# A change to a kernel

A Trainium2 kernel in raw Bass. Each change is traced through the code before it is run; then its result is given, and at the end why.

## The inputs

The reference program's inputs, by name, type and shape:

~~~text
L0_attn_x: float32 [2, 2048, 256]
L0_attn_Wq: float32 [256, 256]
L0_attn_bq: float32 [256]
L0_attn_Wk: float32 [256, 256]
L0_attn_bk: float32 [256]
L0_attn_Wv: float32 [256, 256]
L0_attn_bv: float32 [256]
L0_attn_Wo: float32 [256, 256]
L0_attn_bo: float32 [256]
L0_ffn_w1: float32 [8, 256, 128]
L0_ffn_b1: float32 [8, 128]
L0_ffn_w2: float32 [8, 128, 256]
L0_ffn_b2: float32 [8, 256]
L0_ffn_centroids: float32 [8, 256]
L0_ffn_w_route: float32 [8, 256]
L0_c: float32 [2, 256]
L0_wmod: float32 [256, 1536]
~~~

## The kernel

This version passes the check below. Parts that the changes do not touch are left out, as marked.

~~~python
import math
import concourse.bass as bass
from concourse import mybir
from contextlib import ExitStack
F32 = mybir.dt.float32
F32R = mybir.dt.float32r
ALU = mybir.AluOpType
ACT = mybir.ActivationFunctionType
AXX = mybir.AxisListType.X
P = 128
LN_EPS = 1e-5
DEN_EPS = 1e-6
NORM_EPS2 = 1e-24
GATE_MIN = 0.25
class Unit:
    def __init__(self, it, h, n_units, per_batch):
        self.it, self.h, self.n_units, self.per_batch = it, h, n_units, per_batch
    def plus(self, d):
        k = self.h + d
        return Unit(self.it + k // 2 if k // 2 else self.it, k % 2, self.n_units, self.per_batch)
    def __bool__(self):
        return not isinstance(self.it, int) or 0 <= 2 * self.it + self.h < self.n_units
    def nth(self, i):
        return isinstance(self.it, int) and 2 * self.it + self.h == i
    def count(self, n=1, c=0):
        return self.it * (2 * n) + (self.h * n + c)
    def tile(self, t):
        return self.it * 4 + (2 * self.h + t)
    def batch(self):
        return self.it // (self.per_batch // 2)
def wait(eng, sem, value):
    if isinstance(value, int) and value <= 0:
# ... lines 33 to 42 stand in the diff
    S, E = x.shape
    B = cT.shape[1]
    NE, _, HID = w1.shape
    NC = E // P
    NT = S // P
    NU = NT // 2
    UPB = NU // B
# ... lines 50 to 54 left out
    with ctx:
        def sb(name, shape, dt=F32):
            return ctx.enter_context(nc.sbuf_tensor(name, shape, dt))
        def skip(name, n_bytes):
            sb(name, [P, n_bytes // 4])
        def sem(name):
            return ctx.enter_context(nc.semaphore(name))
        def unit(u):
            return Unit(u // 2, u % 2, NU, UPB)
# ... lines 64 to 71 left out
        x_sb = sb("x_sb", [P, NT, E])
        q_sb = sb("q_sb", [P, NT, E])
        ident = sb("ident", [P, P])
        ones_r = sb("ones_r", [P, P], F32R)
        ones_f = ones_r[:, :].bitcast(F32)
# ... lines 77 to 86 left out
        early = sb("early", [P, NC * 6 * E])
        wmod_sb = early[:, :].rearrange("p (c n) -> p c n", c=NC)
        qz = early[:, 0:2 * E].rearrange("p (t e) -> p t e", t=2)
        wv_sb = early[:, 2 * E:4 * E].rearrange("p (c n) -> p c n", c=NC)
        kv_b = early[:, 4 * E:5 * E].rearrange("p (c n) -> p c n", c=NC)
# ... lines 92 to 99 stand in the diff
        mod_row = sb("mod_row", [P, B, 5, E])
        hid_pair = sb("hid_pair", [P, 2, NP * 4 * P], F32R)
# ... lines 102 to 130 stand in the diff
        w2_raw = w_raw[:, NE:2 * NE, :]
# ... lines 132 to 136 left out
        b2_r = sb("b2_r", [P, E], F32R)
# ... lines 138 to 142 left out
        SLOTS = 4
# ... lines 144 to 149 left out
        nat = sb("nat", [P, SLOTS, 2, E])
        nat_e = sb("nat_e", [P, 2, E])
        tr_f = sb("tr_f", [P, 2, NC, 2 * P])
        skip("ahead_of_tr", 192)
        tr_hi = sb("tr_hi", [P, 3, NC, 2 * P], F32R)
        tr_lo = sb("tr_lo", [P, 3, NC, 2 * P], F32R)
# ... lines 156 to 162 stand in the diff
        z = sb("z", [P, 2, NH])
# ... lines 164 to 173 left out
        gT_f = sb("gT_f", [4 * NE, 2, 2 * P])
        gT_r = sb("gT_r", [P, 2, 2 * P], F32R)
        bank = [ctx.enter_context(nc.psum_tensor(f"bank{i}", [P, 512], F32)) for i in range(8)]
# ... lines 177 to 182 stand in the diff
        scratch = bank[1][:, 2 * P + 8 * NE:]
        logit, second_of, g_sel = (
            scratch[:, 2 * i * NE:2 * (i + 1) * NE].rearrange("p (t e) -> p t e", t=2) for i in range(3))
        d_c = sem("d_c"); d_wmod = [sem(f"d_wmod{k}") for k in range(3)]; d_qk = [sem(f"d_qk{c}") for c in range(NC)]
# ... lines 187 to 199 left out
        w_hi_done = sem("w_hi_done"); w_hi_end = sem("w_hi_end"); w_ready = sem("w_ready")
# ... lines 201 to 211 stand in the diff
        e_st = sem("e_st"); e_stats = sem("e_stats"); e_eps = sem("e_eps"); e_pow = sem("e_pow")
# ... lines 213 to 223 left out
        def wait_alone(eng, met, on, value):
            wait(eng, on, value)
            if not isinstance(value, int):
                eng.sem_inc(met, 1)
# ... lines 228 to 233 left out
        def gated(p):
# ... lines 235 to 242 stand in the diff
            return any(u.nth(j) for j in range(2, 5))
        def weight_rows(i, part):
            if isinstance(i, int) and i >= NE:
                return w2_parts[part][:, i - NE:i - NE + 1, :]
            return w1_parts[part][:, bass.ds(i, 1), :]
        def slot_of(u):
            return u.count() % SLOTS
        def rstd_call(u):
# ... lines 251 to 261 stand in the diff
            return bank[1] if u.nth(0) else bank[0]
# ... lines 263 to 269 left out
        def _(sp):
# ... lines 271 to 276 left out
            def load_wmod(k):
                cols_k = slice(k * 2 * E, (k + 1) * 2 * E)
                sp.dma_start(wmod_sb[:, :, cols_k], wmod_chunks[:, :, cols_k]).then_inc(d_wmod[k], 16)
            load_x(0, 0)
            load_wmod(0)
            for c in range(NC):
# ... lines 283 to 288 stand in the diff
            load_x(1, 1)
            sp.dma_start(w1_raw[:, 0, :, :], w1[:, 0:P, :].rearrange("e p j -> p e j")).then_inc(d_w, 16)
# ... lines 291 to 299 stand in the diff
            sp.dma_start(mod_row[:, :, 4, :], mod_dram[:, 4, :].partition_broadcast(P)).then_inc(bo_got, 16)
            sp.wait_ge(modrow_step, 5)
            for g, k in enumerate(MOD_ROWS):
                sp.dma_start(mod_dram[:, k, :], mod_of[32 * g:32 * g + B, :]).then_inc(mod_put, 16)
# ... lines 304 to 309 stand in the diff
                             x_sb[:, bass.ds(u.tile(0), 2), :]).then_inc(y_out[u.h], 16)
            def put_gates(u):
                wait(sp, e_gT, u.count(1, 1))
                sp.dma_start(g_dram[u.h, :, :], gT_f[0:NE, u.h, :]).then_inc(g_put, 16)
# ... lines 314 to 336 left out
        def _(pool):
            gp = nc.gpsimd
# ... lines 339 to 348 left out
            pool.wait_ge(const_step, 4)
# ... lines 350 to 356 stand in the diff
                if not eps_made:
                    gp.tensor_scalar(neg_mean[:, of, :], mv[:, of, :, 0], -1.0, None, ALU.mult)
                    gp.tensor_scalar(var_eps[:, of, :], mv[:, of, :, 1], LN_EPS, None, ALU.add).then_inc(eps, 1)
                wait(pool, eps, made)
                gp.tensor_tensor(rstd[:, of, :], var_eps[:, of, :], halves, ALU.pow).then_inc(power, 1)
                wait(pool, power, made)
                gp.tensor_tensor(neg_mr[:, of, :], neg_mean[:, of, :], rstd[:, of, :], ALU.mult).then_inc(done, 1)
            def rstd_a(u, n=1):
                wait(pool, a_stats, u.count(1, n))
                wait(pool, a_xn, u.count(1, n - SLOTS))
# ... lines 367 to 390 stand in the diff
                gp.tensor_tensor(xt, xt, of_batch(mod_row[:, :, 4, :], u.batch()).to_broadcast([P, 2, E]), ALU.add)\
                  .then_inc(a_bo, 1)
            def step_a(u):
                if u.nth(UPB + 6):
# ... lines 395 to 406 stand in the diff
                    make_prod(unit(0))
# ... lines 408 to 513 left out
            for u in range(1, NU):
                step_a(unit(u))
                if u == UPB - 2:
# ... lines 517 to 536 stand in the diff
            ac.activation(bqk_r[0:1, :], bqk_raw[0:1, :], ACT.Copy).then_inc(bqk_ready, 1)
            def normalise(u):
# ... lines 539 to 546 stand in the diff
                wait(act, a_tp, u.count(1, 1))
                if u.plus(-2):
                    wait(act, a_lo, lo_calls(u.plus(-2)))
                tp = bank[5][:, :].rearrange(chunks, c=NC)
                for c in range(NC):
# ... lines 552 to 561 stand in the diff
            def negative_part(u, t):
                wait(act, a_qk, u.count(2, t + 1))
                ac.activation(e_sb[:, t, :], bank[2 + t][:, :], ACT.Relu, scale=-1.0).then_inc(a_neg, 1)
            def exp_qk(u, t):
                wait(act, a_neg, u.count(2, t + 1))
                ac.activation(e_sb[:, t, :], e_sb[:, t, :], ACT.Exp, scale=-1.0).then_inc(a_exp, 1)
            def keep_ksum_kv():
                act.wait_ge(f_ksum, B)
# ... lines 570 to 583 stand in the diff
            def hi_o(u):
# ... lines 585 to 605 left out
            def square(u):
                wait(act, e_h, u.count(1, 1))
                wait(act, e_rn, u.count(1, -1))
                for t in range(2):
                    ac.activation(xn[:, t, :], nat_e[:, t, :], ACT.Square,
                                  accum_out=h_n2[:, u.h, t:t + 1]).then_inc(e_sq, 1)
# ... lines 612 to 624 stand in the diff
                    hi_e(unit(0))
# ... lines 626 to 629 left out
                if u.nth(UPB + 6):
# ... lines 631 to 636 stand in the diff
# ... lines 637 to 647 left out
            for c, (tp_done, hf, hi) in enumerate(((a_tp_first, a_hf_first, a_hi_first), (a_tp, a_hf, a_hi))):
                act.wait_ge(tp_done, 1)
                ac.activation(tr_f[:, 0, c, :], bank[5 + c][:, 0:2 * P], ACT.Identity,
                              bias=mod_col[:, c, 0:1], scale=mod_col[:, 2 + c, 0:1]).then_inc(hf, 1)
# ... lines 652 to 657 stand in the diff
                    ac.activation(b2_t, b2_raw, ACT.Copy).then_inc(b2_split, 1)
                    act.wait_ge(warm_done, 1)
                else:
                    rows = slice(32 * (part - 1), 32 * (part - 1) + NE)
# ... lines 662 to 678 left out
            def step_e(u):
# ... lines 680 to 683 left out
# ... lines 684 to 690 stand in the diff
# ... lines 691 to 726 left out
        def _(pe):
            te = nc.tensor
            def mm3(out_ap, l_hi, l_lo, r_hi, r_lo, start, stop, shared=False):
                te.matmul(out_ap, l_hi, r_hi, start=start, stop=False, skip_group_check=shared)
                te.matmul(out_ap, l_hi, r_lo, start=False, stop=False, skip_group_check=shared)
                return te.matmul(out_ap, l_lo, r_hi, start=False, stop=stop, skip_group_check=shared)
# ... lines 733 to 739 left out
            def tp_first():
                pe.wait_ge(a_xn, 1)
                for c, done in enumerate((a_tp_first, a_tp)):
                    for t in range(2):
                        last = te.transpose(bank[5 + c][:, t * P:(t + 1) * P], nat[:, 0, t, c * P:(c + 1) * P], ident[:, :])
# ... lines 745 to 756 stand in the diff
                    if u.nth(0) and t == 0:
                        pe.wait_ge(a_hi if c else a_hi_first, 1)
                        pe.wait_ge(qk_ready, c + 1)
                        for w in (wqk_hi, wqk_lo):
                            te.matmul(bank[2][:, :], tr_hi[:, 0, c, 0:P], w[:, c, :], start=(c == 0 and w is wqk_hi), stop=False)
# ... lines 762 to 769 stand in the diff
                te.matmul(bank[2 + t][:, :], ones_r[:, :], bqk_r[:, :], start=False, stop=True).then_inc(a_qk, 1)
# ... lines 771 to 776 stand in the diff
                                         k_sb[:, u.h, t, :], start=(first_of_batch and t == 0 and c == 0),
# ... lines 778 to 790 stand in the diff
                    attend(unit(1))
# ... lines 792 to 797 stand in the diff
# ... lines 798 to 808 left out
                if u.plus(-1):
# ... lines 810 to 817 stand in the diff
                for c in range(NC):
                    last = te.matmul(bank[0][:, k * B:(k + 1) * B], wmod_sb[:, c, k * P:(k + 1) * P],
                                     c_silu[:, c, :], start=(c == 0), stop=(c == NC - 1))
# ... lines 821 to 833 stand in the diff
# ... lines 834 to 837 left out
            def sum_centroids():
                pe.wait_ge(cent_sq_ready, 1)
                pe.wait_ge(modcol_ready, 1)
                for c in range(NC):
                    last = te.matmul(bank[0][:, 0:NE], ones_f, cent_sq[:, c, :], start=(c == 0), stop=(c == NC - 1))
# ... lines 843 to 853 stand in the diff
# ... lines 854 to 863 left out
            def attend(u):
# ... lines 865 to 870 left out
                for t in range(2):
                    tok = slice(t * P, (t + 1) * P)
                    to = bank[0][:, t * E:(t + 1) * E]
# ... lines 874 to 882 left out
            def route(u):
# ... lines 884 to 891 left out
            def first(u, p):
# ... lines 893 to 897 left out
                if u.nth(0) and p == 0:
# ... lines 899 to 905 stand in the diff
                    for c in range(NC):
                        last = mm3(to, w1_hi[:, c, e, :], w1_lo[:, c, e, :], tr_hi[:, h, c, :], tr_lo[:, h, c, :],
                                   c == 0, c == NC - 1)
                last.then_inc(e_f1, 1)
            def second(u, p):
# ... lines 911 to 918 left out
                for t in range(2):
                    tok = slice(t * P, (t + 1) * P)
                    to = sums(u, t)
# ... lines 922 to 999 left out
        def _(dve):
# ... lines 1001 to 1029 left out
            def split_a(u):
                h = u.h
# ... lines 1032 to 1037 stand in the diff
            dve.wait_ge(c_exp_ready, 1)
            ve.tensor_scalar(c_den[:, :, :], c_exp[:, :, :], 1.0, None, ALU.add).then_inc(silu_step, 1)
            ve.bn_stats(stats[:, 0, 1, :], x_sb[:, 1, :]).then_inc(a_st, 1)
# ... lines 1041 to 1055 left out
            stats_a(u0.plus(1))
# ... lines 1057 to 1062 stand in the diff
            dve.wait_ge(d_small, 16 * N_SMALL)
            TT(cent_sq[:, :, :], route_raw[:, :, 0:NE], route_raw[:, :, 0:NE], ALU.mult).then_inc(cent_sq_ready, 1)
# ... lines 1065 to 1083 left out
            def mod_rows_read():
                dve.wait_ge(modrow_done, 1)
                ve.tensor_scalar(gate_sign, gates, 0.0, 2.0, ALU.is_ge, ALU.mult).then_inc(modrow_step, 1)
                for g in (2, 3):
                    rows = slice(32 * g, 32 * g + B)
# ... lines 1089 to 1098 left out
            def bias_o():
                dve.wait_ge(modrow_step, 5)
                TT(ga_bo, bo_raw, mod_of[0:B, :], ALU.mult).then_inc(bo_ready, 1)
            def feature_map(u, t):
                h = u.h
# ... lines 1104 to 1150 stand in the diff
                by_chunk = product[:, :].rearrange(chunks, c=NC)
                TT(by_chunk, by_chunk, mod_row[:, b:b + 1, 0, :].to_broadcast([P, NC, E]), ALU.mult).then_inc(f_m_read, 1)
# ... lines 1153 to 1259 left out
            def step_e(u):
# ... lines 1261 to 1303 left out
                if u and not at_end(u):
# ... lines 1305 to 1314 stand in the diff
            def ahead_of_norm(u):
# ... lines 1316 to 1318 left out
            def step_a(u):
# ... lines 1320 to 1323 left out
                if any(u.nth(j) for j in range(UPB + 5, UPB + 8)):
# ... lines 1325 to 1336 stand in the diff
                    add_attention(unit(1))
# ... lines 1338 to 1348 stand in the diff
                if u.nth(UPB + 4):
# ... lines 1350 to 1356 left out
                    modulate_e(unit(0))
# ... lines 1358 to 1365 stand in the diff
                    mod_rows_clip()
# ... lines 1367 to 1381 left out
def kernel(**inputs):
# ... lines 1383 to 1386 left out
    B, S, E = a["attn_x"].shape
    route = np.concatenate([a["ffn_centroids"].T, a["ffn_w_route"].T], axis=1)
# ... lines 1389 to 1396 stand in the diff
        "b2": np.concatenate([a["ffn_b2"], a["ffn_b2"]]),
# ... lines 1398 to 1410 left out
~~~

## The check

Each version is built for the chip and then run in the instruction-level simulator with its race detector on. The run must end, and the outputs must be finite and agree with the reference within bounds. A version can fail by a data race, a semaphore race, a deadlock, NaN or inf, wrong values, a read of memory that it has not written, or a refusal by the build. The simulator fills memory that was never written with NaN and refuses most reads of bytes that still belong to an earlier tile.

## Change 1, to the kernel above

~~~diff
--- before.py
+++ after.py
@@ -33,10 +33,10 @@
         return
     eng.wait_ge(sem, value)
 HALVES = (0, 64)
-WARM = (24, 6)
+WARM = 24
 N_SMALL = 3
 MOD_ROWS = (0, 3, 1, 2)
-IN_HALVES = 8
+PLAIN = 3
 SINGLE_POWERS = 8
 BO_STEPS = (6, 8, 8, 10, 14, 15)
 def adaln_block(nc, x, wqkvT, rows, cols, woT, w1, w2, b2, cT, wmod, out):
@@ -92,8 +92,9 @@
         kv_m = early[:, 5 * E:6 * E].rearrange("p (c n) -> p c n", c=NC)
         n_prod = 2 * NH * (D + 1)
         prod = early[:, 6 * E:6 * E + n_prod].rearrange("p (k d) -> p k d", d=D + 1)
-        xk_sb = early[:, 6 * E + n_prod:6 * E + n_prod + NC * NC * (P + B)].rearrange(
-            "p (c k n) -> p c k n", c=NC, k=NC)
+        xk_sb = early[:, 6 * E + n_prod:6 * E + n_prod + NC * E].rearrange("p (c n) -> p c n", c=NC)
+        last_scaled_row = early[:, 0:2 * E]
+        wv_first = early[:, 4 * E:6 * E].rearrange("p (c n) -> p c n", c=NC)
         Z_AHEAD = 5
         z_ahead = early[:, 11 * E - Z_AHEAD * 2 * NH:11 * E].rearrange("p (u t h) -> p u t h", u=Z_AHEAD, t=2)
         mod_col = sb("mod_col", [P, 4, B])
@@ -102,29 +103,30 @@
         hid_hi, hid_lo = (hid_pair[:, i, :].rearrange("p (s j n) -> p s j n", s=NP, j=2) for i in range(2))
         setup_r = hid_pair[:, :, :].rearrange("p i n -> p (i n)")
         n_qk = NC * 2 * E
-        wqk_hi, wqk_lo = (setup_r[:, i * n_qk:(i + 1) * n_qk].rearrange("p (c n) -> p c n", c=NC) for i in range(2))
-        wqk_raw = q_sb[:, 0:NC * 2, :].rearrange("p (c k) e -> p c (k e)", c=NC)
+        wqk_parts = [setup_r[:, i * n_qk:(i + 1) * n_qk].rearrange("p (c n) -> p c n", c=NC) for i in range(4)]
+        wqk_hi, wqk_lo = wqk_parts[0:2]
+        fold_parts = [wqk_parts[2:4], wqk_parts[0:2]]
+        wqk_raw = q_sb[:, 12:12 + NC * 2, :].rearrange("p (c k) e -> p c (k e)", c=NC)
         m_hi = sb("m_hi", [P, B, NC, E], F32R)
         m_lo = sb("m_lo", [P, B, NC, E], F32R)
         skip("ahead_of_qz", 64)
         qz_hi = sb("qz_hi", [P, NC, E], F32R)
         qz_lo = sb("qz_lo", [P, NC, E], F32R)
         hid_g = sb("hid_g", [P, 2, 2, 2 * P])
-        k_sum = hid_g
+        last_row = hid_g[:, :, :, :].rearrange("p s j n -> p (s j n)")[:, 0:3 * E]
         g_bc = sb("g_bc", [P, NP, 2, 2 * P])
         setup_f = g_bc[:, :, :, :].rearrange("p s j n -> p (s j n)")
         bqk_raw, bo_raw = setup_f[0:33, 0:2 * E], setup_f[0:B, 2 * E:3 * E]
         b2_raw = setup_f[0:NE, 3 * E:4 * E]
         mod_of = setup_f[:, 4 * E:5 * E]
-        bqk_t = setup_r[0:33, 2 * n_qk:2 * n_qk + 2 * E]
-        b2_t = setup_r[0:NE, 2 * n_qk + 2 * E:2 * n_qk + 3 * E]
+        b2_t = setup_f[0:NE, 5 * E:6 * E].bitcast(F32R)
+        bqk_t = setup_f[0:33, 6 * E:8 * E].bitcast(F32R)
         gate_sign, gate_abs, gate_size = (q_sb[0:64, 8 + k, :] for k in range(3))
         skip("ahead_of_bqk", 128)
         bqk_r = sb("bqk_r", [P, 2 * E], F32R)
         cols_sb = sb("cols_sb", [P, NC * 2 * NE + NC + NE])
         route_raw = cols_sb[:, 0:NC * 2 * NE].rearrange("p (c n) -> p c n", c=NC)
-        bv_sb = cols_sb[:, NC * 2 * NE:NC * 2 * NE + NC]
-        b1_sb = cols_sb[:, NC * 2 * NE + NC:]
+        b1_sb = cols_sb[:, NC * 2 * NE:NC * 2 * NE + NE]
         wo_sb = sb("wo_sb", [P, NC, E])
         w_raw = q_sb[:, NT - 2 * NE:NT, :]
         w1_raw = w_raw[:, 0:NE, :].rearrange("p (c g) (k j) -> p c (g k) j", c=NC, k=E // HID)
@@ -156,7 +158,7 @@
         e_sb = sb("e_sb", [P, 2, 2 * E])
         k_sb = sb("k_sb", [P, 2, 2, E])
         y_g = k_sb[:, 1, :, :]
-        bv_all = sb("bv_all", [P, NC, B])
+        last_scale = sb("last_scale", [P, NC * B])
         ksum_row = sb("ksum_row", [P, B, E])
         ga_bo = ksum_row[0:B, 0, :]
         den = sb("den", [P, 2, NH])
@@ -177,6 +179,10 @@
         chunks = "p (c n) -> p c n"
         mod_dram = nc.dram_tensor("mod_dram", (B, 5, E), F32, kind="Internal").ap()
         g_dram = nc.dram_tensor("g_dram", (2, NE, 2 * P), F32, kind="Internal").ap()
+        folded = [q_sb[:, 4:4 + NC * 2, :].rearrange("p (c k) e -> p c (k e)", c=NC), tr_f.rearrange("p h c n -> p h (c n)")]
+        c_sum = nat_e[0:B, :, :].rearrange("p t e -> p (t e)")
+        c_hi, c_lo = (m[0:B, 2, :, :].rearrange("p c n -> p (c n)") for m in (tr_hi, tr_lo))
+        cv_sum, bv_raw = gT_f[0:B, 0, :], gT_f[0:B, 1, :]
         xn = bank[7][:, :].rearrange("p (t e) -> p t e", t=2)
         lgT = bank[1][0:4 * NE, 0:2 * P]
         lg = bank[1][:, 2 * P:2 * P + 8 * NE].rearrange("p (t k) -> p t k", t=2)
@@ -201,11 +207,16 @@
         a_bo = sem("a_bo")
         bqk_step = sem("bqk_step"); qk_hi_end = sem("qk_hi_end"); bqk_ready = sem("bqk_ready")
         a_st = sem("a_st"); a_eps = sem("a_eps"); a_stats = sem("a_stats"); a_pow = sem("a_pow"); a_rstd = sem("a_rstd")
+        a_one = sem("a_one"); d_last = sem("d_last"); d_bv = sem("d_bv")
+        c_made = sem("c_made"); c_kept = sem("c_kept"); c_hi_made = sem("c_hi_made"); c_split = sem("c_split"); scale_made = sem("scale_made")
+        scale_kept = sem("scale_kept"); row_scaled = sem("row_scaled"); folded_made = sem("folded_made")
+        fold_hi = sem("fold_hi"); fold_lo = sem("fold_lo"); d_fold = [sem(f"d_fold{b}") for b in range(B)]
+        cv_made = sem("cv_made"); cv_kept = sem("cv_kept"); v_row = sem("v_row"); v_folded = sem("v_folded"); d_vfold = sem("d_vfold")
         a_tp_first = sem("a_tp_first"); a_hf_first = sem("a_hf_first"); a_hi_first = sem("a_hi_first")
-        a_xn = sem("a_xn"); a_tp = sem("a_tp"); a_hf = sem("a_hf"); a_hi = sem("a_hi"); a_hi_end = sem("a_hi_end"); a_lo = sem("a_lo")
+        a_xn = sem("a_xn"); a_tp = sem("a_tp"); a_hf = sem("a_hf"); a_hi = sem("a_hi"); a_lo = sem("a_lo")
         a_qk = sem("a_qk"); a_exp = sem("a_exp"); a_neg = sem("a_neg")
-        a_fm = sem("a_fm"); a_kst = sem("a_kst"); a_kv = sem("a_kv"); f_acc = sem("f_acc"); f_shift = sem("f_shift"); f_kvt = sem("f_kvt"); f_bv = sem("f_bv")
-        f_ksum = sem("f_ksum"); f_ksrow = sem("f_ksrow"); f_step = sem("f_step"); f_kvm = sem("f_kvm")
+        a_fm = sem("a_fm"); a_kv = sem("a_kv"); f_acc = sem("f_acc"); f_kvt = sem("f_kvt")
+        f_ksum = sem("f_ksum"); f_ksrow = sem("f_ksrow"); f_kvm = sem("f_kvm")
         f_m = sem("f_m"); f_m_hi = sem("f_m_hi"); f_m_read = sem("f_m_read"); f_ready = sem("f_ready")
         o_prod = sem("o_prod"); o_den = sem("o_den"); o_z = sem("o_z"); o_qz = sem("o_qz"); o_tp = sem("o_tp")
         o_hi = sem("o_hi"); o_lo = sem("o_lo"); o_y = sem("o_y"); o_x1 = sem("o_x1")
@@ -235,8 +246,10 @@
             return bank[2 + p][:, :] if p == NP - 1 else hid_g[:, p % 2, :, :].rearrange("p j n -> p (j n)")
         def sums(u, t):
             return bank[7 * t][:, 0:E] if u.nth(NU - 1) else bank[6][:, t * E:(t + 1) * E]
-        def cast_late(u):
-            return any(u.nth(j) for j in range(UPB + 1, NU))
+        def plain(u):
+            return any(u.nth(j) for j in range(PLAIN))
+        def weights_of(u):
+            return wqk_parts[0:2] if plain(u) else fold_parts[u.batch()]
         def weights_late(u):
             return any(u.nth(j) for j in range(UPB + 1, UPB + 4))
         def weights_ahead(u):
@@ -251,11 +264,13 @@
             return u if u < SINGLE_POWERS else SINGLE_POWERS + (u - SINGLE_POWERS) // 2
         def lo_calls(u, t=1):
             k = u.count()
-            return 2 * k + t + 1 if k < IN_HALVES else IN_HALVES + k + 1
+            return 2 * k + t + 1 if k < PLAIN else PLAIN + k + 1
         def xk_bank(b):
             return bank[6 if b else 4][:, :]
         def kvt(b, c):
-            return bank[6][:, E + c * P:E + (c + 1) * P] if b else bank[1][:, c * (P + B):(c + 1) * (P + B)]
+            return bank[6][:, E + c * P:E + (c + 1) * P] if b else bank[1][:, c * P:(c + 1) * P]
+        def last_feature(n):
+            return ident[:, P - 1:P].to_broadcast([P, n])
         def z_of(u):
             return next((z_ahead[:, j, :, :] for j in range(Z_AHEAD) if u.nth(j)), z[:, :, :])
         def norm_bank(u):
@@ -283,6 +298,7 @@
                 sp.dma_start(wqk_raw[:, c, :], wqkvT[c * P:(c + 1) * P, 0:2 * E]).then_inc(d_qk[c], 16)
                 if c == 0:
                     load_x(0, 1)
+            sp.dma_start(last_row, wqkvT[E - 1, :].partition_broadcast(P)).then_inc(d_last, 16)
             load_wmod(1)
             load_wmod(2)
             load_x(1, 0)
@@ -291,9 +307,16 @@
             sp.dma_start(w1_raw[:, 1, :, :], w1[:, P:2 * P, :].rearrange("e p j -> p e j")).then_inc(d_w, 16)
             sp.dma_start(w2_raw, w2.rearrange("e p d -> p e d")).then_inc(d_w, 16)
             sp.dma_start(wo_sb[:, :, :], woT.rearrange("(c p) n -> p c n", p=P)).then_inc(d_wo, 16)
+            def put_rows(b):
+                sp.wait_ge(c_split, 1)
+                sp.wait_ge(fold_lo, NC * (b + 1))
+                for to, of in zip(fold_parts[b], (c_hi, c_lo)):
+                    sp.dma_start(to[P - 1:P, 1, :], of[b:b + 1, :]).then_inc(d_fold[b], 16)
             for it in range(2, NU // 2):
                 load_x(it, 0)
                 load_x(it, 1)
+                if it == 2:
+                    put_rows(0)
             sp.wait_ge(bo_ready, 1)
             sp.dma_start(mod_dram[:, 4, :], ga_bo).then_inc(bo_put, 16)
             sp.wait_ge(bo_put, 16)
@@ -304,6 +327,11 @@
             sp.wait_ge(mod_put, 16 * len(MOD_ROWS))
             sp.dma_start(mod_row[:, :, 0:4, :], mod_dram[:, 0:4, :].partition_broadcast(P)).then_inc(mod_got, 16)
             sp.dma_start(wv_sb, wqkvT[:, 2 * E:3 * E].rearrange("(c p) n -> p c n", p=P)).then_inc(d_wv, 16)
+            put_rows(1)
+            sp.wait_ge(cv_kept, 1)
+            sp.wait_ge(v_folded, B)
+            for b, to in enumerate((wv_first, wv_sb)):
+                sp.dma_start(to[P - 1:P, 1, :], cv_sum[b:b + 1, :]).then_inc(d_vfold, 16)
             def store(u):
                 wait(sp, e_y, u.count(1, 1))
                 sp.dma_start(out_tiles[:, bass.ds(u.tile(0), 2), :],
@@ -350,7 +378,10 @@
             gp.affine_select(out=heads, in_=heads, compare_op=ALU.is_ge, fill=0.0,
                              base=D - 1, pattern=[[D, P // D], [0, D]], channel_multiplier=-1)\
               .then_inc(const_ready, 1)
-            gp.memset(k_sum[:, :, :, :], 0.0).then_inc(a_kst, 1)
+            gp.memset(nat[:, PLAIN, :, E - 1:E], 1.0).then_inc(a_one, 1)
+            def one_for_last(u):
+                wait(pool, a_tp, u.count(1, 1))
+                gp.memset(nat[:, slot_of(u), :, E - 1:E], 1.0).then_inc(a_one, 1)
             def make_rstd(made, i, n, eps, power, done, eps_made=False):
                 of = slice(i, i + n)
                 halves = minus_half[:, 0:2 * n].rearrange("p (i t) -> p i t", t=2)
@@ -367,24 +398,23 @@
                 make_rstd(rstd_call(u.count()) + 1, slot_of(u), n, a_eps, a_pow, a_rstd)
             def split_lo(u):
                 h = u.h
-                if cast_late(u):
-                    wait(pool, a_hi_end, u.count(1, 1) - (UPB + 1))
-                else:
-                    wait(pool, a_hi, u.count(1, 1))
+                wait(pool, a_hi, u.count(1, 1))
                 wait(pool, a_qk, u.count(2, -2))
-                for t in range(2) if u.count() < IN_HALVES else (None,):
-                    tok = slice(None) if t is None else slice(t * P, (t + 1) * P)
+                for t in range(2):
+                    tok = slice(t * P, (t + 1) * P)
                     gp.tensor_tensor(tr_lo[:, h, :, tok], tr_f[:, h, :, tok], tr_hi[:, h, :, tok].bitcast(F32),
                                      ALU.subtract).then_inc(a_lo, 1)
+            def low_folded(b, c):
+                pool.wait_ge(fold_hi, NC * b + c + 1)
+                gp.tensor_tensor(fold_parts[b][1][:, c, :], folded[b][:, c, :], fold_parts[b][0][:, c, :].bitcast(F32),
+                                 ALU.subtract).then_inc(fold_lo, 1)
             def split_weights_lo(i):
-                pool.wait_ge(w_hi_end, i + 1)
+                if i < 3 or UPB + 1 <= i <= UPB + 3:
+                    pool.wait_ge(w_hi_end, i + 1 if i < 3 else 3 + i - UPB)
+                else:
+                    pool.wait_ge(w_hi_done, i + 1 - 3 - 3 * (i > UPB + 3))
                 gp.tensor_tensor(weight_rows(i, 1), w_raw[:, i:i + 1, :], weight_rows(i, 0).bitcast(F32), ALU.subtract)\
                   .then_inc(w_ready, 1)
-            def add_ksum(u):
-                b = u.batch()
-                wait(pool, a_fm, u.count(2, 2))
-                wait_alone(pool, met_g, a_kst, u.count(1, 1))
-                gp.tensor_tensor(k_sum[:, b, :, :], k_sum[:, b, :, :], k_sb[:, u.h, :, :], ALU.add).then_inc(a_kst, 1)
             def add_bo(u):
                 wait_alone(pool, met_g, a_xn, u.count(1, 1))
                 xt = x_sb[:, bass.ds(u.tile(0), 2), :]
@@ -395,12 +425,20 @@
                     rstd_e(unit(0))
                 if any(u.nth(j) for j in range(SINGLE_POWERS - 2)):
                     rstd_a(u.plus(2))
-                if u.plus(1):
+                if plain(u):
+                    one_for_last(u)
+                if plain(u.plus(1)):
                     split_lo(u.plus(1))
-                if u.plus(-1):
-                    add_ksum(u.plus(-1))
+                if u.nth(1):
+                    for c in range(NC):
+                        low_folded(0, c)
+                if u.nth(5):
+                    for c in range(NC):
+                        low_folded(1, c)
                 if weights_ahead(u):
                     split_weights_lo(u.count(1, -2))
+                if u.plus(-3):
+                    split_weights_lo(u.count())
                 if u.nth(UPB + 2):
                     pool.wait_ge(f_ksrow, 1)
                     gp.memset(prod[:, :, D:D + 1], DEN_EPS)
@@ -517,20 +555,20 @@
                     normalise_centroids()
             norm_e(u0)
             make_qz(unit(2))
-            add_ksum(unit(NU - 1))
             pipeline(gp, step_e, -1, 6, NU - 6)
         @block.scalar
         def _(act):
             ac = nc.scalar
             act.dma_start(c_sb[:, :, :], cT.rearrange("(c p) b -> p c b", p=P)).then_inc(d_c, 16)
-            act.dma_start(bqk_raw[0:1, :], rows[:, 0:2 * E]).then_inc(d_bias, 16)
+            act.dma_start(bqk_raw[0:B, :], rows[0, 0:2 * E].partition_broadcast(B)).then_inc(d_bias, 16)
             act.dma_start(bqk_raw[32:33, :], rows[:, 0:2 * E]).then_inc(d_bias, 16)
             act.wait_ge(d_c, 16)
             ac.activation(c_exp[:, :, :], c_sb[:, :, :], ACT.Exp, scale=-1.0).then_inc(c_exp_ready, 1)
-            small = [(bo_raw, rows[0, 2 * E:3 * E].partition_broadcast(B)), (cols_sb[:, :], cols), (b2_raw, b2[0:NE, :])]
+            small = [(bo_raw, rows[0, 2 * E:3 * E].partition_broadcast(B)), (cols_sb[:, 0:NC * 2 * NE + NE], cols), (b2_raw, b2[0:NE, :])]
             assert len(small) == N_SMALL
             for to, of in small:
                 act.dma_start(to, of).then_inc(d_small, 16)
+            act.dma_start(bv_raw, rows[0, 3 * E:4 * E].partition_broadcast(B)).then_inc(d_bv, 16)
             act.wait_ge(zero_rows, 1)
             act.wait_ge(d_bias, 32)
             ac.activation(bqk_t[32:33, :], bqk_raw[32:33, :], ACT.Copy).then_inc(bqk_step, 1)
@@ -539,8 +577,9 @@
                 i = slot_of(u)
                 wait(act, a_rstd, rstd_call(u.count()) + 1)
                 wait(act, a_kv, u.count(1, 1 - SLOTS))
+                n = E if plain(u) else E - 1
                 for t in range(2):
-                    last = ac.activation(nat[:, i, t, :], x_sb[:, u.tile(t), :], ACT.Identity,
+                    last = ac.activation(nat[:, i, t, 0:n], x_sb[:, u.tile(t), 0:n], ACT.Identity,
                                          bias=neg_mr[:, i, t:t + 1], scale=rstd[:, i, t:t + 1])
                 last.then_inc(a_xn, 1)
             def modulate(u, b):
@@ -552,10 +591,29 @@
                     last = ac.activation(tr_f[:, u.h, c, :], tp[:, c, :], ACT.Identity,
                                          bias=of_batch(mod_col[:, c, :], b), scale=of_batch(mod_col[:, 2 + c, :], b))
                 last.then_inc(a_hf, 1)
-            def cast_activations(u):
-                wait(act, a_hf, u.count(1, 1))
+            def cast_transposed(u):
+                wait(act, a_tp, u.count(1, 1))
                 wait(act, a_qk, u.count(2, -2))
-                ac.activation(tr_hi[:, u.h, :, :], tr_f[:, u.h, :, :], ACT.Copy).then_inc(a_hi_end, 1)
+                ac.activation(tr_hi[:, u.h, :, :].rearrange("p c n -> p (c n)"), bank[5][:, :], ACT.Copy).then_inc(a_hi, 1)
+            def scale_last_row(b):
+                act.wait_ge(d_last, 16)
+                act.wait_ge(scale_kept, 1)
+                wait(act, folded_made, NC * b)
+                ac.activation(last_scaled_row, last_row[:, 0:2 * E], ACT.Identity,
+                              scale=last_scale[:, b:b + 1]).then_inc(row_scaled, 1)
+            def scale_last_value_row():
+                act.wait_ge(folded_made, NC * B)
+                for b in range(B):
+                    last = ac.activation(last_scaled_row[:, b * E:(b + 1) * E], last_row[:, 2 * E:3 * E], ACT.Identity,
+                                         scale=last_scale[:, b:b + 1])
+                last.then_inc(v_row, 1)
+            def cast_folded(b, c):
+                act.wait_ge(folded_made, NC * b + c + 1)
+                wait(act, a_qk, 2 * PLAIN * b)
+                ac.activation(fold_parts[b][0][:, c, :], folded[b][:, c, :], ACT.Copy).then_inc(fold_hi, 1)
+            def cast_c():
+                act.wait_ge(c_kept, 1)
+                ac.activation(c_hi, c_sum, ACT.Copy).then_inc(c_hi_made, 1)
             def cast_weights(i):
                 act.wait_ge(d_w, 48)
                 ac.activation(weight_rows(i, 0), w_raw[:, i:i + 1, :], ACT.Copy).then_inc(w_hi_end, 1)
@@ -570,14 +628,11 @@
                 act.wait_ge(f_kvt, NC * B)
                 ac.activation(ksum_row[:, 1, :], bank[6][:, 0:E], ACT.Copy)
                 ac.activation(kv_b[:, :, :].rearrange("p c n -> p (c n)"), bank[6][:, E:2 * E], ACT.Copy).then_inc(f_ksrow, 1)
-            def scale_xk(b):
+            def keep_xk(b):
                 act.wait_ge(a_kv, UPB * (b + 1))
-                wait(act, f_kvm, b)
-                for c in range(NC):
-                    last = ac.activation(xk_sb[:, c, :, 0:P],
-                                         xk_bank(b)[:, c * E:(c + 1) * E].rearrange("p (k n) -> p k n", k=NC), ACT.Identity,
-                                         scale=mod_col[:, 2 + c, b:b + 1])
-                last.then_inc(f_acc, 1)
+                wait(act, f_ksum, b)
+                wait(act, f_kvt, NC * b)
+                ac.activation(xk_sb[:, :, :].rearrange("p c n -> p (c n)"), xk_bank(b), ACT.Copy).then_inc(f_acc, 1)
             def hi_m(b, product):
                 act.wait_ge(f_m_read, b + 1)
                 ac.activation(m_hi[:, b, :, :].rearrange("p c n -> p (c n)"), product[:, :], ACT.Copy).then_inc(f_m_hi, 1)
@@ -612,13 +667,13 @@
             def step_a(u):
                 if u.nth(UPB + 4):
                     hi_m(0, bank[1])
+                if u.nth(UPB + 1):
+                    keep_xk(0)
                 negative_part(u, 0)
-                if u.nth(UPB + 1):
-                    scale_xk(0)
-                if u.plus(1):
+                if plain(u.plus(1)):
                     modulate(u.plus(1), u.plus(1).batch())
-                if u.plus(1) and cast_late(u.plus(1)):
-                    cast_activations(u.plus(1))
+                elif u.plus(1):
+                    cast_transposed(u.plus(1))
                 exp_qk(u, 0)
                 if u.nth(NU - 1):
                     square(unit(0))
@@ -631,6 +686,17 @@
                     hi_o(unit(1))
                 if u.plus(2):
                     normalise(u.plus(2))
+                if u.nth(0):
+                    cast_c()
+                    for c in range(NC):
+                        cast_folded(0, c)
+                if u.nth(3):
+                    scale_last_row(1)
+                if u.nth(5):
+                    for c in range(NC):
+                        cast_folded(1, c)
+                if u.nth(6):
+                    scale_last_value_row()
                 if u.nth(UPB + 4):
                     hi_o(unit(0))
                 if u.plus(1) and weights_late(u.plus(1)):
@@ -652,6 +718,7 @@
                 act.wait_ge(hf, 1)
                 ac.activation(tr_hi[:, 0, c, :], tr_f[:, 0, c, :], ACT.Copy).then_inc(hi, 1)
             normalise(u0.plus(1))
+            scale_last_row(0)
             def split_b2_hi(part):
                 if part == 0:
                     act.wait_ge(d_small, 16 * N_SMALL)
@@ -684,7 +751,7 @@
                 if u.nth(0):
                     keep_ksum_kv()
                 if u.nth(-1):
-                    scale_xk(1)
+                    keep_xk(1)
                 if u.plus(3):
                     hi_o(u.plus(3))
                 if u:
@@ -745,12 +812,20 @@
                     last.then_inc(done, 1)
             def tp_a(u):
                 wait(pe, a_xn, u.count(1, 1))
-                wait(pe, a_hf, u.count(1, 0))
+                if plain(u.plus(-1)):
+                    wait(pe, a_hf, u.count(1, 0))
+                else:
+                    wait(pe, a_lo, lo_calls(u.plus(-1)))
+                if u.nth(PLAIN):
+                    pe.wait_ge(a_one, 1)
                 transposes(nat[:, slot_of(u), :, :], bank[5]).then_inc(a_tp, 1)
             def qk(u, t):
                 h = u.h
                 if not u.nth(0) or t:
                     wait(pe, a_lo, lo_calls(u, t))
+                if t == 0 and (u.nth(PLAIN) or u.nth(UPB)):
+                    pe.wait_ge(d_fold[u.batch()], 32)
+                w_hi, w_lo = weights_of(u)
                 tok = slice(t * P, (t + 1) * P)
                 wait(pe, a_fm, u.count(2, t - 1))
                 for c in range(NC):
@@ -762,8 +837,12 @@
                         pe.wait_ge(a_lo, c + 1)
                         te.matmul(bank[2][:, :], tr_lo[:, 0, c, 0:P], wqk_hi[:, c, :], start=False, stop=False)
                         continue
-                    mm3(bank[2 + t][:, :], tr_hi[:, h, c, tok], tr_lo[:, h, c, tok],
-                        wqk_hi[:, c, :], wqk_lo[:, c, :], c == 0, False)
+                    last = mm3(bank[2 + t][:, :], tr_hi[:, h, c, tok], tr_lo[:, h, c, tok],
+                        w_hi[:, c, :], w_lo[:, c, :], c == 0, not plain(u) and c == NC - 1)
+                    if not plain(u) and c == NC - 1:
+                        last.then_inc(a_qk, 1)
+                if not plain(u):
+                    return
                 if u.nth(0) and t == 0:
                     pe.wait_ge(ones_ready, 1)
                     pe.wait_ge(bqk_ready, 2)
@@ -771,6 +850,8 @@
             def xk(u):
                 b, first_of_batch, last_of_batch = u.batch(), u.nth(0) or u.nth(UPB), u.nth(UPB - 1) or u.nth(NU - 1)
                 wait(pe, a_fm, u.count(2, 2))
+                if plain(u):
+                    wait(pe, a_one, u.count(1, 2))
                 for t in range(2):
                     for c in range(NC):
                         last = te.matmul(xk_bank(b)[:, c * E:(c + 1) * E], nat[:, slot_of(u), t, c * P:(c + 1) * P],
@@ -778,13 +859,19 @@
                                          stop=(last_of_batch and t == 1), skip_group_check=True)
                 last.then_inc(a_kv, 1)
             def kv_of(b, c):
-                pe.wait_ge(d_wv, 16)
+                pe.wait_ge(d_vfold, 16 * B)
                 pe.wait_ge(f_acc, b + 1)
-                pe.wait_ge(f_shift, 1)
+                values = wv_sb if b else wv_first
                 for k in range(NC):
-                    last = te.matmul(kvt(b, c), wv_sb[:, k, c * P:(c + 1) * P], xk_sb[:, k, c, 0:P if b else P + B],
+                    last = te.matmul(kvt(b, c), values[:, k, c * P:(c + 1) * P], xk_sb[:, k, c * P:(c + 1) * P],
                                      start=(k == 0), stop=(k == NC - 1))
                 last.then_inc(f_kvt, 1)
+            def value_constants():
+                pe.wait_ge(d_wv, 16)
+                pe.wait_ge(c_kept, 1)
+                for c in range(NC):
+                    last = te.matmul(bank[1][0:B, 0:E], mod_col[:, c, :], wv_sb[:, c, :], start=(c == 0), stop=(c == NC - 1))
+                last.then_inc(cv_made, 1)
             def step_a(u):
                 qk(u, 0)
                 if u.nth(NU - 1):
@@ -792,6 +879,8 @@
                     tp_e(unit(0))
                 if u.plus(1):
                     tp_a(u.plus(1))
+                if u.nth(6):
+                    value_constants()
                 if u.nth(UPB + 1):
                     sum_k(0, bank[0][:, 0:E])
                 if u.nth(UPB + 2):
@@ -810,8 +899,9 @@
                     xk(u.plus(-1))
             u0 = unit(0)
             pe.wait_ge(zero_first, 1)
-            for _ in range(WARM[0]):
-                te.matmul(bank[3][:, 0:E], b2_r[:, 0:P], b2_r[:, :], start=True, stop=True)
+            for _ in range(WARM):
+                last = te.matmul(bank[3][:, 0:E], b2_r[:, 0:P], b2_r[:, :], start=True, stop=True)
+            last.then_inc(warm_done, 1)
             pe.wait_ge(d_wmod[0], 16)
             pe.wait_ge(silu_ready, 1)
             for k in range(4):
@@ -821,13 +911,16 @@
             last.then_inc(modcol_done, 1)
             pe.wait_ge(const_ready, 1)
             tp_first()
-            for _ in range(WARM[1]):
-                last = te.matmul(bank[3][:, 0:E], b2_r[:, 0:P], b2_r[:, :], start=True, stop=True)
-            last.then_inc(warm_done, 1)
+            pe.wait_ge(modcol_ready, 1)
+            te.matmul(bank[7][:, 0:B], last_feature(P), mod_col[:, 3, :], start=True, stop=True).then_inc(scale_made, 1)
+            for c in range(NC):
+                last = te.matmul(bank[1][0:B, :], mod_col[:, c, :], wqk_raw[:, c, :], start=(c == 0), stop=(c == NC - 1))
+            last.then_inc(c_made, 1)
             def mod_rows():
                 pe.wait_ge(d_wmod[1], 16)
                 pe.wait_ge(d_wmod[2], 16)
                 pe.wait_ge(wide_ready, 1)
+                pe.wait_ge(scale_kept, 1)
                 for c in range(NC):
                     for g, k in enumerate(MOD_ROWS):
                         last = te.matmul(bank[7][32 * g:32 * (g + 1), 0:E], c_wide[:, c, :],
@@ -843,11 +936,9 @@
                 last.then_inc(cent_done, 1)
             step_a(unit(1))
             def sum_k(b, to):
-                pe.wait_ge(a_kst, UPB * (b + 1) + 1)
+                pe.wait_ge(f_acc, b + 1)
                 pe.wait_ge(cent_n2_ready, 1)
-                for t in range(2):
-                    last = te.matmul(to, ones_f, k_sum[:, b, t, :], start=(t == 0), stop=(t == 1))
-                last.then_inc(f_ksum, 1)
+                te.matmul(to, last_feature(P), xk_sb[:, 1, :], start=True, stop=True).then_inc(f_ksum, 1)
             def make_m(b, to):
                 pe.wait_ge(d_wo, 16)
                 pe.wait_ge(f_kvm, b + 1)
@@ -899,7 +990,7 @@
                     pe.wait_ge(w_ready, NU)
                     pe.wait_ge(a_fm, 2 * NU - 1)
                 if u.nth(0) and p == NP - 1:
-                    pe.wait_ge(a_hf, NU)
+                    pe.wait_ge(a_lo, PLAIN + NU)
                 for j in range(2):
                     e = 2 * p + j
                     to = bank[2 + p][:, 2 * P * j:2 * P * (j + 1)]
@@ -1032,6 +1123,33 @@
                 wait(dve, a_hf, u.count(1, 1))
                 wait(dve, a_qk, u.count(2, -2))
                 ve.tensor_copy(tr_hi[:, h, :, :], tr_f[:, h, :, :]).then_inc(a_hi, 1)
+            def low_transposed(u):
+                wait(dve, a_hi, u.count(1, 1))
+                wait(dve, a_qk, u.count(2, -2))
+                TT(tr_lo[:, u.h, :, :].rearrange("p c n -> p (c n)"), bank[5][:, :],
+                   tr_hi[:, u.h, :, :].rearrange("p c n -> p (c n)").bitcast(F32), ALU.subtract).then_inc(a_lo, 1)
+            def fold(b, c):
+                dve.wait_ge(row_scaled, b + 1)
+                if b:
+                    dve.wait_ge(a_lo, 2 * PLAIN)
+                ve.scalar_tensor_tensor(folded[b][:, c, :], wqk_raw[:, c, :], mod_col[:, 2 + c, b:b + 1], last_scaled_row,
+                                        ALU.mult, ALU.subtract).then_inc(folded_made, 1)
+            def keep_c():
+                dve.wait_ge(c_made, 1)
+                TT(c_sum, bank[1][0:B, :], bqk_raw[0:B, :], ALU.add).then_inc(c_kept, 1)
+            def low_c():
+                dve.wait_ge(c_hi_made, 1)
+                TT(c_lo, c_sum, c_hi.bitcast(F32), ALU.subtract).then_inc(c_split, 1)
+            def keep_value_constants():
+                dve.wait_ge(cv_made, 1)
+                dve.wait_ge(d_bv, 16)
+                TT(cv_sum, bank[1][0:B, 0:E], bv_raw, ALU.add).then_inc(cv_kept, 1)
+            def fold_values(b):
+                dve.wait_ge(v_row, 1)
+                for c in range(NC):
+                    last = ve.scalar_tensor_tensor((wv_sb if b else wv_first)[:, c, :], wv_sb[:, c, :], mod_col[:, 2 + c, b:b + 1],
+                                                   last_scaled_row[:, b * E:(b + 1) * E], ALU.mult, ALU.subtract)
+                last.then_inc(v_folded, 1)
             u0 = unit(0)
             dve.wait_ge(x_in[0], 16)
             ve.bn_stats(stats[:, 0, 0, :], x_sb[:, 0, :])
@@ -1057,6 +1175,8 @@
             eps_a(u0.plus(1))
             dve.wait_ge(qk_hi_end, 1)
             low_weights(1)
+            dve.wait_ge(scale_made, 1)
+            ve.tensor_copy(last_scale[:, 0:B], bank[7][:, 0:B]).then_inc(scale_kept, 1)
             for c, hi in enumerate((a_hi_first, a_hi)):
                 dve.wait_ge(hi, 1)
                 TT(tr_lo[:, 0, c, :], tr_f[:, 0, c, :], tr_hi[:, 0, c, :].bitcast(F32), ALU.subtract).then_inc(a_lo, 1)
@@ -1104,47 +1224,30 @@
                 wait(dve, a_exp, u.count(2, t + 1))
                 if t == 0:
                     wait(dve, a_kv, u.count(1, -1))
-                    wait(dve, a_kst, u.count(1, 0))
+                    if u.nth(2):
+                        dve.wait_ge(fold_lo, NC)
+                    if u.nth(6):
+                        dve.wait_ge(folded_made, NC * B)
                 ve.scalar_tensor_tensor(q_sb[:, u.tile(t), :], bank[2 + t][:, 0:E], 1.0, e_sb[:, t, 0:E],
                                         ALU.add, ALU.max)
                 ve.scalar_tensor_tensor(k_sb[:, h, t, :], bank[2 + t][:, E:2 * E], 1.0, e_sb[:, t, E:2 * E],
                                         ALU.add, ALU.max).then_inc(a_fm, 1)
-            def keep_shifts():
-                dve.wait_ge(modcol_ready, 1)
-                for c in range(NC):
-                    last = ve.tensor_copy(xk_sb[:, c, :, P:], mod_col[:, c:c + 1, :].to_broadcast([P, NC, B]))
-                last.then_inc(f_shift, 1)
             def split_weights(u):
                 i = u.count()
                 dve.wait_ge(d_w, 48)
-                src = w_raw[:, i:i + 1, :]
-                hi = weight_rows(i, 0)
-                if weights_late(u):
-                    wait(dve, w_hi_end, 3 + u.count(1, 1) - (UPB + 1))
-                else:
-                    ve.tensor_copy(hi, src).then_inc(w_hi_done, 1)
-                    wait(dve, w_hi_done, i + 1 - 3 - 3 * (i > UPB + 3))
-                TT(weight_rows(i, 1), src, hi.bitcast(F32), ALU.subtract).then_inc(w_ready, 1)
+                if not weights_late(u):
+                    ve.tensor_copy(weight_rows(i, 0), w_raw[:, i:i + 1, :]).then_inc(w_hi_done, 1)
             def keep_ksum(b, sums):
                 dve.wait_ge(f_ksum, b + 1)
                 ve.tensor_copy(ksum_row[:, b, :], sums).then_inc(f_ksrow, 1)
-            def mask_kv(b, c):
-                dve.wait_ge(f_ksrow, b + 1)
-                dve.wait_ge(f_kvt, NC * b + c + 1)
-                made = kv_b[:, c, :] if b else kvt(b, c)[:, 0:P]
-                ve.scalar_tensor_tensor(kv_b[:, c, :], ksum_row[:, b, c * P:(c + 1) * P], bv_all[:, c, b:b + 1],
-                                        made, ALU.mult, ALU.add).then_inc(f_step, 1)
-            def shift_bias():
-                dve.wait_ge(f_kvt, NC)
-                for c in range(NC):
-                    last = TT(bv_all[:, c, :], kvt(0, c)[:, P:], bv_sb[:, c:c + 1].to_broadcast([P, B]), ALU.add)
-                last.then_inc(f_bv, 1)
-                dve.wait_ge(f_bv, 1)
             def place_kv(b):
-                dve.wait_ge(f_step, NC * (b + 1))
-                wait(dve, f_m, b)
+                dve.wait_ge(f_kvt, NC * (b + 1))
+                if b:
+                    dve.wait_ge(f_ksrow, B)
+                    dve.wait_ge(f_m, b)
                 mask = head_mask[:, :].rearrange("p (o n) -> p o n", o=1).to_broadcast([P, NC, P])
-                TT(kv_m, kv_b, mask, ALU.mult).then_inc(f_kvm, 1)
+                made = kv_b if b else bank[1][:, 0:E].rearrange(chunks, c=NC)
+                TT(kv_m, made, mask, ALU.mult).then_inc(f_kvm, 1)
             def scale_m(b, product):
                 dve.wait_ge(f_m, b + 1)
                 dve.wait_ge(mod_got, 16)
@@ -1305,10 +1408,7 @@
                     lo_hid(u, NP - 1)
                 if u.plus(5) and not u.nth(-1):
                     denominators(u.plus(5))
-                if u.nth(2):
-                    mask_kv(1, 0)
                 if u.nth(3):
-                    mask_kv(1, 1)
                     place_kv(1)
                 if u.nth(4):
                     scale_m(1, bank[7])
@@ -1325,12 +1425,12 @@
                     denominators(u.plus(-3 - UPB))
                 if u.plus(-3):
                     split_weights(u)
-                if u.nth(UPB):
-                    dve.wait_ge(w_ready, UPB + 1)
-                if u.nth(NU - 1):
-                    dve.wait_ge(w_ready, NU)
-                if u.plus(1) and not cast_late(u.plus(1)):
+                if plain(u.plus(1)):
                     split_a(u.plus(1))
+                elif u.plus(1):
+                    low_transposed(u.plus(1))
+                if u.count() >= UPB:
+                    dve.wait_ge(w_ready, 2 * (u.count() - UPB) + 2)
                 feature_map(u, 0)
                 if u.nth(NU - 1):
                     lo_e(unit(0))
@@ -1338,11 +1438,7 @@
                 feature_map(u, 1)
                 if u.nth(UPB + 1):
                     keep_ksum(0, bank[0][:, 0:E])
-                    keep_shifts()
                 if u.nth(UPB + 2):
-                    shift_bias()
-                    mask_kv(0, 0)
-                    mask_kv(0, 1)
                     place_kv(0)
                 if u.nth(UPB + 3):
                     scale_m(0, bank[1])
@@ -1358,8 +1454,21 @@
                 for k in ahead_of_norm(u.count()):
                     stats_a(unit(k))
             stats_a(unit(2))
+            keep_c()
             for u in range(NU):
                 step_a(unit(u))
+                if u == 0:
+                    for c in range(NC):
+                        fold(0, c)
+                    low_c()
+                if u == 4:
+                    for c in range(NC):
+                        fold(1, c)
+                if u == 6:
+                    keep_value_constants()
+                if u == 7:
+                    for b in range(B):
+                        fold_values(b)
                 if u == 1:
                     mod_rows_read()
                 if u == 2:
@@ -1389,8 +1498,8 @@
     given = {
         "x": a["attn_x"].reshape(B * S, E),
         "wqkvT": np.concatenate([a["attn_Wq"].T, a["attn_Wk"].T, a["attn_Wv"].T], axis=1),
-        "rows": np.concatenate([a["attn_bq"], a["attn_bk"], a["attn_bo"]]).reshape(1, 3 * E),
-        "cols": np.concatenate([route[:P], route[P:], a["attn_bv"].reshape(2, P).T, a["ffn_b1"].T], axis=1),
+        "rows": np.concatenate([a["attn_bq"], a["attn_bk"], a["attn_bo"], a["attn_bv"]]).reshape(1, 4 * E),
+        "cols": np.concatenate([route[:P], route[P:], a["ffn_b1"].T], axis=1),
         "woT": a["attn_Wo"].T,
         "w1": a["ffn_w1"],
         "w2": a["ffn_w2"],
~~~

### Trace

1. Hunks in diff order.
- Constants: `WARM = 24`, `PLAIN = 3`; `IN_HALVES` goes.
- `early`: `xk_sb` reshaped; `last_scaled_row` at 0:2E, `wv_first` at 4E:6E.
- `wqk_parts` gets four parts, `fold_parts` is added, `wqk_raw` moves to `q_sb` tiles 12..15; `last_row` sits in `hid_g`; `b2_t` and `bqk_t` sit in `setup_f`.
- `last_scale`, `folded`, `c_sum`, `c_hi`, `c_lo`, `cv_sum`, `bv_raw`, and new semaphores.
- `plain`, `weights_of`, `lo_calls`, `kvt`, `last_feature`.
- SP: `last_row` load, `put_rows`, value rows.
- Pool: `one_for_last`, `split_lo` for plain units only, `low_folded`, all of `split_weights_lo`; `add_ksum` goes.
- ACT: `cast_transposed`, `scale_last_row`, `cast_folded`, `cast_c`, `keep_xk`.
- PE: `tp_a`, `qk`, `xk`, `kv_of`, `value_constants`, two setup matmuls, `sum_k`.
- DVE: `low_transposed`, `fold`, `keep_c`, `low_c`, `fold_values`, `keep_value_constants`; `mask_kv` and the shifts go.
- Host: `rows` and `cols` change width.

2. Sizes. `any(u.nth(j) for j in range(UPB + 5, UPB + 8))` and the weight loop over i = 3..NU-1 agree with UPB = 8, NU = 16, NT = 32, NE = 8, E = 256, NC = 2. Then `w_raw` is `q_sb` tiles 16..31, `wqk_raw` 12..15, `folded[0]` 4..7, gates 8..10: disjoint.

3. Are `q_sb` bytes overwritten too soon? Unit 2 writes tiles 4,5 after `if u.nth(2): dve.wait_ge(fold_lo, NC)`. `fold_lo` at 2 means Pool has read `folded[0]`, and each Pool read followed the ACT cast through `fold_hi`. Unit 6 writes tiles 12,13 after `folded_made` reaches 4, and the PE read of `wqk_raw` ended before `keep_c`. Closed by those two waits.

4. `last_scaled_row` lies over `wmod_sb` columns 0:2E of chunk 0. ACT waits `scale_kept`, which follows `scale_made`, a PE matmul after the four modcol matmuls. The Trainium skill (TensorE) states that matmuls complete in program order, so those reads are over. For batch 1, `folded_made` at 2 protects the row; for values, 4.

5. Folding with `tr_f` as `folded[1]`: `fold(1, c)` runs after DVE step 4 and waits `a_lo` at 6. DVE itself did `low_transposed(3)`, (4) and (5) by then. Could 6 be reached without Pool's second half of unit 2? By that point qk(4,1) was needed for `feature_map(4, 1)`, and qk(4, .) waits `a_lo` at 8, which is 2 + 4 + 2 only if all of Pool's four are in, or else if unit 5 counts early. This makes the mixture on `a_lo` worth counting from the start.

6. `a_lo` increments. Unit 0: two by DVE. Units 1 and 2: two each by Pool, `split_lo(u.plus(1))` in Pool steps 0 and 1. Units 3..15: one each by DVE, `low_transposed`. Total 2 + 4 + 13 = 19, and `pe.wait_ge(a_lo, PLAIN + NU)` is 19. `lo_calls`: unit 2 gives 5 for t = 0 and 6 for t = 1; unit 3 gives 3 + 3 + 1 = 7. Totals agree.

7. The first handover, DVE to Pool: `split_lo(1)` waits `a_hi` at 2, made by DVE's `split_a(1)` after both unit-0 subtractions in its order. Ordered.

8. The second handover, Pool to DVE: can unit 3's DVE increment come before Pool's sixth? PE step 2 runs `qk(u, 0)`, `tp_a(u.plus(1))`, then qk(2,1). qk(2,0) waits `a_lo` at 5: only the first half of Pool's `split_lo(2)`. `tp_a(3)` waits `a_xn` at 4, and, since `plain(u.plus(-1))` holds for unit 2, `wait(pe, a_hf, u.count(1, 0))`, that is 3, then `a_one` at 1. None names Pool's second half; the initial memset made `a_one` 1.

9. Follow it on. ACT step 2: `negative_part(2, 0)` waits `a_qk` at 5, which qk(2,0) gives; then `cast_transposed(3)` waits `a_tp` at 4 and `a_qk` at 4, and raises `a_hi` to 4. DVE step 2: `low_transposed(3)` waits `a_hi` at 4 and `a_qk` at 4, then increments `a_lo`. All of this follows from Pool's increment 5, not 6.

10. Could another printed chain close it? `normalise(3)` needs `a_rstd` from `rstd_a(3)`, which Pool issues ahead of `split_lo(2)`. `xk(0)` waits `a_one` at 2, from Pool step 0. DVE's `fold_lo` wait does follow `split_lo(2)` on Pool, but it stands in `feature_map(2, 0)`, after `low_transposed(3)`. `put_rows(0)` reaches PE only at qk(3,0) through `d_fold`. So printed lines leave Pool's sixth increment and DVE's unordered.

11. Consequence: qk(2,1) waits `a_lo` at 6 to read `tr_lo[:, 0, :, 128:256]`. The value 6 can be 2 + 3 by DVE and Pool plus DVE's unit 3, with Pool's write still running. Two different increments can meet one wait. The old code had Pool make every increment after unit 0, so it had no such pair. Elided lines of DVE's `step_a` could hold a wait, but no printed one does.

12. The handover of `a_hi`, DVE's 3 to ACT's 4: qk(2,0) needs Pool's half, which needed `a_hi` at 3. Ordered.

13. Bank 5: `tp_a(4)` waits `a_lo` at 7, after both the ACT and DVE reads of unit 3. `low_transposed` has one PSUM input and one SBUF input, legal by the Trainium skill (PSUM).

14. `wqk_raw` read by PE for `c_made`: no `d_qk` wait on PE is printed; the order could come through `modcol_ready`, whose producer is in left-out lines. This remains a possible data race, undecided on the page.

15. Weights: `w_ready` now rises on Pool alone, in the order i = 0, 1, 3, 2, 4 and on; DVE at u = 8 waits 2, at u = 9 waits 4, at u = 15 waits 16. For i = 12, `w_hi_done` at 7 equals units 3..8 and 12. Closed.

16. `last_row` needs 768 of 1024 words in `hid_g`; `bqk_t` ends at 8E = 2048 in `g_bc`. ACT's `cast_c` waits `c_kept`, made before DVE's loop, so no cycle there; `cast_folded(0, c)` waits for `fold` after step 0, whose features need ACT work issued earlier.

17. `wv_first` overlaps `kv_b` and `kv_m`; `place_kv(0)` writes `kv_m` after `f_kvt` at 2, so after kv_of(0, .) read it.

18. Weighing: the arithmetic and counts hold, and no deadlock shows. The unordered pair on `a_lo` in step 8 exists on every schedule as a missing order, and is met in unit 2. The PE read in step 14 ranks second because its deciding lines are unseen. The forecast is a semaphore race on `a_lo`.

Verdict before the run: it fails with a semaphore race (chance of passing: 27 in 100).

### Result

The version was refused by the build.

~~~text
ValueError: only gpsimd can initiate dmas that cast (dtypes that differ, or float32r to float32r), but attempted to cast in_=AP(tensor=SBTensorHandle(name='tr_hi', shape=VecI64([128, 3, 2, 256]), dtype=dt.float32r, base_partition=0, manual_sbuf_range=None, manual_base_name=None, donated_from=None), offset=1024, ap=[[1536, 1], [1, 512]], const_val=None, runtime_checks=(), dep_tracking_offset=None) to out=AP(tensor=SBTensorHandle(name='hid_pair', shape=VecI64([128, 2, 2048]), dtype=dt.float32r, base_partition=0, manual_sbuf_range=None, manual_base_name=None, donated_from=None), offset=522752, ap=[[4096, 1], [1, 512]], const_val=None, runtime_checks=(), dep_tracking_offset=None)
  line 1517, in kernel: adaln_block(nc, *args, out)
  line 284, in adaln_block: @block.sync
  line 319, in _: put_rows(0)
  line 314, in put_rows: sp.dma_start(to[P - 1:P, 1, :], of[b:b + 1, :]).then_inc(d_fold[b], 16)
~~~

## Trying a fix

The message refuses a DMA issued from SP whose two sides are float32r, because even float32r to float32r counts as a cast. Input offset 1024 in `tr_hi` is slot 2, 2 * 512, so it is `c_hi` for `b = 0`. Output offset 522752 is 127 * 4096 + 2048 + 512: partition P - 1, third part of `hid_pair`, chunk 1. That is the first copy of `put_rows(0)`, which the change added. The `c_lo` copy and both copies of `put_rows(1)` pass the same line. A repair has to copy the same bytes under a plain dtype. ACT and DVE have already made these values float32r, so viewing both sides as F32 at this one line covers all four copies and keeps SP, its queue and the waits. The other printed DMAs that the change adds use F32 tiles.

~~~diff
--- before.py
+++ after.py
@@ -312,5 +312,5 @@
                 sp.wait_ge(fold_lo, NC * (b + 1))
                 for to, of in zip(fold_parts[b], (c_hi, c_lo)):
-                    sp.dma_start(to[P - 1:P, 1, :], of[b:b + 1, :]).then_inc(d_fold[b], 16)
+                    sp.dma_start(to[P - 1:P, 1, :].bitcast(F32), of[b:b + 1, :].bitcast(F32)).then_inc(d_fold[b], 16)
             for it in range(2, NU // 2):
                 load_x(it, 0)
~~~

Both access patterns become F32 of the same size, so no cast remains and the byte movement is unchanged. No count or space total moves. The engines after SP had not been built, so a further refusal may show there. The larger risk is the one of steps 8 to 11: Pool's sixth increment of `a_lo` and DVE's increment for unit 3 have no printed order. A semaphore race is the likely next result. Chance of passing: 27 in 100.

The patched version failed with a data race.

~~~text
RaceCondition: Single-core race (core 0)
READ(q_sb) without proper synchronization with prior op WRITE(q_sb) that updates d_qk0 to 16, but this READ only waited on d_qk0 >= 0. The prior op is SDMA packets on HWDGE queue of SP (qSPDynamicHW) engines 0,1,2,3,4,5,6,7,8,9,10,11,12,13,14,15 (#2 on engine 0).
Prior Instruction I-54 :  SP DMACopy out=[dt.float32@q_sb_set+3072:[[8192, 128], [1, 512]]] in=[dt.float32@in_wqkvT_set:[[768, 128], [1, 512]]] queue=qSPDynamicHW mode=Copy oob_is_err=True cce_op=AluOpType.bypass single_packet=False ant_dge_precooked=True  update:S[d_qk0]+=16
Current Instruction I-2052 :  PE Matmult out=[dt.float32@bank1_set:[[512, 2], [1, 512]]] in=[dt.float32@q_sb_set+3072:[[8192, 128], [1, 512]], dt.float32@mod_col_set:[[8, 128], [1, 2]]] start_tensor_calc=True stop_tensor_calc=False tile_size=(128, 32) tile_position=(0, 0) 
~~~

### A second try, on top of the first

The first fault is gone: the build passed, and a data race that it hid now shows. Step 14 left it open. SP's I-54 loads `wqk_raw[:, 0, :]`, at offset 3072 = 12 * E, and raises `d_qk0` to 16. PE's I-2052 is the first `c_made` matmul, which reads those bytes having waited on `d_qk0` for 0. Its `modcol_ready` wait does not cover the load. Each new matmul needs `d_qk[c]` at 16. `keep_c` may have the same slip: it reads the loaded `bqk_raw[0:B, :]` with no printed `d_bias` wait, and both loads make 32. Steps 8 to 11 leave another missing order in the change: DVE's `a_lo` increment for unit 3 can replace Pool's sixth. DVE must wait for 2 * PLAIN = 6 ahead of it.

~~~diff
--- before.py
+++ after.py
@@ -915,4 +915,5 @@
             te.matmul(bank[7][:, 0:B], last_feature(P), mod_col[:, 3, :], start=True, stop=True).then_inc(scale_made, 1)
             for c in range(NC):
+                pe.wait_ge(d_qk[c], 16)
                 last = te.matmul(bank[1][0:B, :], mod_col[:, c, :], wqk_raw[:, c, :], start=(c == 0), stop=(c == NC - 1))
             last.then_inc(c_made, 1)
@@ -1125,4 +1126,6 @@
                 ve.tensor_copy(tr_hi[:, h, :, :], tr_f[:, h, :, :]).then_inc(a_hi, 1)
             def low_transposed(u):
+                if u.nth(PLAIN):
+                    dve.wait_ge(a_lo, 2 * PLAIN)
                 wait(dve, a_hi, u.count(1, 1))
                 wait(dve, a_qk, u.count(2, -2))
@@ -1137,4 +1140,5 @@
             def keep_c():
                 dve.wait_ge(c_made, 1)
+                dve.wait_ge(d_bias, 32)
                 TT(c_sum, bank[1][0:B, :], bqk_raw[0:B, :], ALU.add).then_inc(c_kept, 1)
             def low_c():
~~~

Each `c_made` matmul now follows its own load, and `keep_c` follows both bias loads. Before unit 3, `a_lo` can reach 6 only by two DVE and four Pool increments. Pool's sixth needs `a_hi` at 3 and `a_qk` at 2, both due earlier, so the new wait closes no printed cycle. No count or space total changes. The remaining risk is a further race or a wrong value in lines that the run has not reached. Chance of passing: 62 in 100.

The patched version passed the check.

The run confirms that the three hunks together pass; the patched version was not run on a chip. None was tested alone, and `keep_c` may have been covered by left-out lines. The patch cures the shown race. It gives up the overlap of `low_transposed(3)` with Pool's second half of unit 2. "DVE must wait" is too strong: PE could wait for `a_lo` at 6 before `tp_a(3)`. "Each new matmul" holds only for the `c_made` pair. In the first try, "A repair has to copy the same bytes under a plain dtype" is too strong as well: by the message, gpsimd may issue a DMA that casts.

## Why change 1 failed

The Trainium skill's DMA page decides the refusal: a float32r source is read as float32, so a float32r destination always casts, and a cast needs the DMA to be issued from GpSimd. Before the change, no printed DMA had a float32r side; such values were written by the compute engines.

The second fault follows the rule for a DMA: a wait for its full completion count, directly or through another engine that waited, shows that its bytes have landed, and here PE had no such wait. Before the change, no printed PE line read `wqk_raw` itself. PE read the split weights behind `qk_ready`, so it needed no wait of its own on the load.

On a chip. The build refuses this version, so no program exists and nothing reaches a chip.

The trace in hindsight. No step checked the dtypes of the new DMAs. Step 1 listed `put_rows`, and step 10 used it only for the order through `d_fold`. Tracing `tr_hi` and `hid_pair` to their `F32R` declarations, beside `sp.dma_start`, would have shown the refusal under that cast rule.

Step 18 ranked a semaphore race first, though a build refusal precedes any run. The first run after the build passed stopped at the race that step 14 had left undecided and step 18 had ranked second. The missing `d_qk` wait beside the new reader was on the page; whether `modcol_ready` covered the load was not, and the run shows that it did not.

The pair on `a_lo` was never shown by a run: the race on `q_sb` was reported first, and the patched version orders the pair. Steps 8 to 11 stay an argument from the printed lines.

Step 5 left a doubt open that closes: `tp_a(5)` stands after `qk(4, 0)` on PE, so unit 5 cannot count towards the 8 that `qk(4, 0)` waits for. All of Pool's increments are then in before `fold(1, c)`. Step 4 miscounts: the loop makes four groups of `NC` = 2 matmuls, so eight, not four; the order it draws from them holds.

To carry over. When a change adds a DMA, trace each side back to its declared dtype and note the issuing engine: dtypes that differ count as a cast, and so does float32r to float32r, and only gpsimd may issue one. When it adds an engine that reads loaded bytes, find the wait on the load, made by that engine or by one that it waits for in turn.
